# A change to a kernel

A Trainium2 kernel in raw Bass. Each change is traced through the code before it is run; then its result is given, and at the end why.

## The inputs

The reference program's inputs, by name, type and shape:

~~~text
L0_attn_x: float32 [8, 512, 128]
L0_attn_P_q: float32 [16, 128, 64]
L0_attn_P_k: float32 [16, 128, 64]
L0_attn_P_v: float32 [16, 128, 64]
L0_attn_P_o: float32 [16, 128, 64]
L0_ffn_Wqkv: float32 [6, 128, 3072]
L0_ffn_q_scale: float32 [6, 64]
L0_ffn_k_scale: float32 [6, 64]
L0_ffn_Wo: float32 [6, 1024, 128]
L0_ffn_ln_g: float32 [6, 128]
L0_ffn_ln_b: float32 [6, 128]
L0_ffn_W1: float32 [6, 128, 682]
L0_ffn_b1: float32 [6, 682]
L0_ffn_W2: float32 [6, 341, 128]
L0_ffn_b2: float32 [6, 128]
~~~

## The kernel

This version passes the check below. Parts that the changes do not touch are left out, as marked.

~~~python
from contextlib import ExitStack
import numpy as np
import concourse.bass as bass
from concourse import mybir
F32 = mybir.dt.float32
F32R = mybir.dt.float32r
BF16 = mybir.dt.bfloat16
ALU = mybir.AluOpType
ACT = mybir.ActivationFunctionType
AX = mybir.AxisListType
NB = 8
T = 512
D = 128
P = 128
MT = T // P
H = 16
DH = 64
DEPTH = 6
NI = DEPTH * NB
WIN = 32
G = 4
HG = H // G
CQ = HG * DH
# ... lines 24 to 27 left out
FCH = [(o, min(P, DI - o)) for o in range(0, DI, P)]
NF = len(FCH)
STEPS = H
NEG = -1e30
LN_EPS = 1e-5
def ge(engine, sem, count):
    if isinstance(count, int) and count <= 0:
        return
    engine.wait_ge(sem, count)
# ... lines 37 to 56 left out
def shifted_loads(sp, x_sh, X, batch, done):
    src, dst = tokens(X, batch).rearrange("p (m d) -> p m d", d=D), x_sh.rearrange("p (m d) -> p m d", d=D)
    half = D // 2
    sp.dma_start(dst[:, :, 0:half], src[:, :, 0:half]).then_inc(done, 16)
    sp.dma_start(dst[1:P, :, half:D], src[0:P - 1, :, half:D]).then_inc(done, 16)
    sp.dma_start(dst[0:1, 1:MT, half:D], src[P - 1:P, 0:MT - 1, half:D]).then_inc(done, 16)
def tokens(X, batch):
    return X[:, batch * T:(batch + 1) * T]
# ... lines 65 to 68 left out
def first_attention(nc, dram, X, ident, banks, w, A, S, X0, kept):
    with ExitStack() as ctx:
        sb = lambda name, shape, dt=F32: ctx.enter_context(nc.sbuf_tensor("f_" + name, shape, dt))
        sem = lambda name: ctx.enter_context(nc.semaphore("f_" + name))
# ... lines 73 to 91 left out
        raw = sb("raw", [P, G, 3 * CQ])
        st, ag = sb("st", [P, MT, 6]), sb("ag", [P, MT, 2])
        ve, rstd, mhalf = sb("ve", [P, MT]), sb("rstd", [P, MT]), sb("mhalf", [P, MT])
# ... lines 95 to 98 left out
        w_hi, w_lo, masks_made = (sem(n) for n in ("w_hi", "w_lo", "masks_made"))
        xh_ready, xl_ready = sem("xh_ready"), sem("xl_ready")
        y_ready, y_out = (sem(n) for n in ("y_ready", "y_out"))
# ... lines 102 to 104 left out
        sum_ready, stats_ready, aggr_ready, var_ready, rstd_ready, x_out = (sem(n) for n in ("sum_ready", "stats_ready", "aggr_ready", "var_ready", "rstd_ready", "x_out"))
        half_set, pad_made = sem("half_set"), sem("pad_made")
# ... lines 107 to 119 left out
        with nc.Block() as block:
            @block.sync
            def _(sp):
                sp.dma_start(xt_sb[:, 0, :], dram["xt"][:, 0:T]).then_inc(xt_loaded[0], 16)
                for dst, src, loaded in ((pw[0][:, :], "pq", wq_loaded), (pw[1][:, :], "pk", wk_loaded), (mask_f[:, :, :], "causal", mask_loaded),
                                         (pick_f[:, :, :], "pick", mask_loaded), (pw[2][:, :], "pv", wv_loaded)):
                    sp.dma_start(dst, dram[src]).then_inc(loaded, 16)
                sp.dma_start(xt_sb[:, 1, :], dram["xt"][:, T:2 * T]).then_inc(xt_loaded[1], 16)
                sp.dma_start(po_sb[:, :, :], dram["po"]).then_inc(wo_loaded, 16)
                sp.dma_start(X[:, :].rearrange("p (n d) -> p n d", d=D), dram["x"]).then_inc(x_loaded, 16)
                for dst, src in w.up_loads(dram, 0) + (w.down_load(dram, 0),) + (
                        (raw[:, :, :], dram["qkv"][0]), (w.scales[:, :, :], dram["scales"][0].partition_broadcast(P)),
                        (w.out[:, :, :], dram["wo"][0]), (A["tabs_c"][:, :, :, :], dram["rot_cos"]),
                        (A["tabs_s"][:, :, :, :], dram["rot_sin"]), (masks_f[:, :, :], dram["windows"])):
                    sp.dma_start(dst, src).then_inc(S["weights"], 16)
                for b in range(2, NB):
                    sp.wait_ge(xl_ready, b - 1)
                    sp.dma_start(xt_sb[:, b % 2, :], dram["xt"][:, b * T:(b + 1) * T]).then_inc(xt_loaded[b % 2], 16)
                for b in range(NB):
                    sp.wait_ge(x_out, b + 1)
                    sp.dma_start(tokens(X0, b), tokens(X, b)).then_inc(kept, 16)
                    if b == 0:
                        sp.wait_ge(pad_made, 1)
                        shifted_loads(sp, A["x_sh"], X, 0, S["x_loaded"])
                for done, count in ((x_loaded, 16), (wo_loaded, 16), (xt_loaded[0], 64), (xt_loaded[1], 64)):
                    sp.wait_ge(done, count)
            @block.tensor
            def _(pe):
                def step(b, j, odd):
# ... lines 149 to 171 left out
                    def projected():
                        if a:
# ... lines 174 to 178 left out
                            part, c = a.pos % 2, slice(a.pos // 2 * P, (a.pos // 2 + 1) * P)
# ... lines 180 to 223 left out
            def _(act):
                def high_w(n):
                    part, c = halves[n]
# ... lines 227 to 236 left out
                def step(b, j, odd):
# ... lines 238 to 241 left out
                    def projected():
                        if a:
                            pair, part = (a.k // 2) % 3, a.pos % 2
# ... lines 245 to 287 left out
            def _(pool):
# ... lines 289 to 291 left out
                def step(b, j, odd):
# ... lines 293 to 303 left out
                    def power(batch):
                        pool.wait_ge(var_ready, batch + 1)
                        pool.tensor_tensor(rstd[:, :], ve[:, :], mhalf[:, :], ALU.pow).then_inc(rstd_ready, 1)
# ... lines 307 to 312 left out
            def _(dve):
                def low_w(n):
                    part, c = halves[n]
                    dve.wait_ge(w_hi, (0, 2, 1, 3, 4, 5).index(n) + 1)
                    dve.tensor_tensor(wl[part][:, c], pw[part][:, c], wh[part][:, c].bitcast(F32), ALU.subtract).then_inc(w_lo, 1)
# ... lines 318 to 326 left out
                def step(b, j, odd):
# ... lines 328 to 331 left out
                    def maxima(turn):
                        if s:
                            for n, i, tile in tiles(s):
                                if n // 2 == turn:
                                    if n % 2 == 0:
                                        dve.wait_ge(logits_ready, 2 * s.k + turn + 1)
                                    ge(dve, exp_ready, 4 * (s.k - 2) + n + 1)
                                    dve.tensor_reduce(negmax[:, s.par, n:n + 1], p_s[tile % F_BANKS][:, 0:(i + 1) * P],
                                                      AX.X, ALU.max, negate=True).then_inc(max_ready, 1)
# ... lines 341 to 366 left out
                    def add(batch):
# ... lines 368 to 371 left out
                        dve.tensor_tensor(xn[:, :], tokens(X, batch), p_z[:, :], ALU.add).then_inc(sum_ready, 1)
                    def stats(batch):
                        dve.wait_ge(sum_ready, batch + 1)
                        statistics(dve, xn, st, ag, ve, stats_ready, aggr_ready, var_ready, batch)
# ... lines 376 to 396 left out
                    if 3 <= b < 7 and j == 1:
                        dve.wait_ge(S["w_hi"], b - 2)
                        low_weights(dve, A, raw[:, b - 3, :], b - 3).then_inc(S["w_lo"], 1)
# ... lines 400 to 405 left out
def statistics(dve, x, st, ag, ve, stats_ready, aggr_ready, var_ready, n):
    for i in range(MT):
        ins = dve.bn_stats(st[:, i, :], x[:, i * D:(i + 1) * D])
    ins.then_inc(stats_ready, 1)
    dve.wait_ge(stats_ready, n + 1)
    dve.memset(ve[:, :], 0.0)
    for i in range(MT):
        ins = dve.bn_aggr(ag[:, i, :], st[:, i, :])
    ins.then_inc(aggr_ready, 1)
    dve.wait_ge(aggr_ready, n + 1)
    dve.tensor_scalar(ve[:, :], ag[:, :, 1], LN_EPS, None, ALU.add).then_inc(var_ready, 1)
def normalise(dve, x, ag, rstd, rstd_ready, out, done, n):
    dve.wait_ge(rstd_ready, n + 1)
    for i in range(MT):
        ins = dve.tensor_scalar(out[:, i * D:(i + 1) * D], x[:, i * D:(i + 1) * D], ag[:, i, 0:1], rstd[:, i:i + 1],
                                ALU.subtract, ALU.mult)
    ins.then_inc(done, 1)
class Weights:
    def __init__(self, nc, ctx):
        sb = lambda name, shape: ctx.enter_context(nc.sbuf_tensor(name, shape, F32))
        self.scales = sb("w_scales", [P, 2, DH])
        self.out = sb("w_out", [P, 8, D])
        self.w1 = sb("w_w1", [P, 2 * DI])
        self.w2 = sb("w_w2", [P, 2, NF, D])
# ... lines 430 to 434 left out
NP = STEPS // 2
LAG_T, LAG_S, LAG_PT, LAG_O, LAG_Y = 2, 4, 6, 7, 7
P_BIAS, P_NORM, P_TURN, P_GATE, P_GATES, P_GELU, P_VALUES, P_X = 1, 1, 2, 3, 4, 5, 6, 7
# ... lines 438 to 447 left out
def prepared(n):
    if n == 0:
        return 0
    return n // NB + 1 if n % NB == 4 and n // NB + 1 < DEPTH else None
def layer_constants(nc, ctx):
    made = {}
    def sb(name, shape, dt=F32):
        made[name] = ctx.enter_context(nc.sbuf_tensor("a_" + name, shape, dt))
# ... lines 456 to 463 left out
def layer_buffers(nc, ctx, made):
    def sb(name, shape, dt=F32):
        made[name] = ctx.enter_context(nc.sbuf_tensor("a_" + name, shape, dt))
    sb("raw", [P, 2, 3 * CQ])
    sb("minus_half", [P, 4 * HG])
# ... lines 469 to 484 left out
    sb("PT", [P, 2, 8, P])
    sb("OT", [P, 2, 2, CQ])
    for n in ("w1h", "w1l"):
        sb(n, [P, 2, 2 * DI], F32R)
# ... lines 489 to 497 stand in the diff
    for n in ("gate", "h"):
        sb(n, [P, NF, T])
def layer_pads(nc, ctx, A):
    sem = lambda name: ctx.enter_context(nc.semaphore("c_" + name))
    zeroed, made = sem("zeroed"), sem("made")
    with nc.Block() as block:
        @block.gpsimd
        def _(pool):
            pool.memset(A["minus_half"][:, :], -0.5).then_inc(zeroed, 1)
            pool.memset(A["QK"][:, :, :, 0:WIN], 0.0).then_inc(zeroed, 1)
            pool.memset(A["PN"][:, :, :, :], 0.0).then_inc(zeroed, 1)
            pool.memset(A["h"][:, NF - 1, :], 1.0).then_inc(zeroed, 1)
            pool.wait_ge(zeroed, 4)
        @block.vector
        def _(dve):
            dve.memset(A["V_even"][0:WIN, :, 0, :], 0.0).then_inc(made, 1)
            dve.memset(A["f_sh"][0:1, D // 2:D], 0.0).then_inc(made, 1)
            dve.memset(A["gate"][:, NF - 1, :], 0.0).then_inc(made, 1)
            dve.wait_ge(made, 3)
def high_weights(act, A, raw, g):
    return act.activation(A["wh"][:, g, :], raw, ACT.Copy)
def low_weights(dve, A, raw, g):
    return dve.tensor_tensor(A["wl"][:, g, :], raw, A["wh"][:, g, :].bitcast(F32), ALU.subtract)
def rotation(dve, A, w, m):
    swap = lambda x: x.rearrange("p s (h f) -> p s h f", h=2)
# ... lines 523 to 529 stand in the diff
        A[n] for n in ("x_sh", "xh", "xl", "sq", "ssq", "ssqc", "rn", "u", "v", "r"))
    QK, V_even, V_odd, E, PN, negmax, esum, erec, PT, OT = (
        A[n] for n in ("QK", "V_even", "V_odd", "E", "PN", "negmax", "esum", "erec", "PT", "OT"))
# ... lines 533 to 544 stand in the diff
    def split_at(n, p):
        g = p // 2 - 1 if n % NB == NB - 1 and p in (2, 4, 6) else G - 1 if n % NB == 0 and n and p == 0 else None
        if g is None:
            return None
        last = n if g < G - 1 else n - 1
        layer = last // NB + 1
        return (layer, g, last * NP + 2 * g + 2) if layer < DEPTH else None
    up_column = lambda c, part: slice(DI * (1 - part) + FCH[c][0], DI * (1 - part) + FCH[c][0] + FCH[c][1])
    with nc.Block() as block:
        @block.sync
        def _(sp):
            moved = {}
            def move_values(a):
                name = f"v_moved{a.half}_{a.layer}"
                m = 2 * a.half
                sp.wait_ge(S["v_out"], a.k + 1)
                ge(sp, S[name], moved.get(name, 0))
                sp.dma_start(V_even[WIN:KW, a.g, m:m + 2, :], V_odd[0:64, a.g, m:m + 2, :]).then_inc(S[name], 16)
# ... lines 563 to 585 stand in the diff
                        load_raw(l, 0)
                        load_raw(l, 1)
                        ge(sp, S["rot"], MT * (l - 1))
                        sp.dma_start(w.scales[:, :, :], dram["scales"][l].partition_broadcast(P)).then_inc(S["scales"], 16)
                    if (i, p) in ((NB - 1, 3), (NB - 1, 5)):
                        load_raw(l, (p + 1) // 2)
                    if (i, p) == (2, 3):
                        sp.wait_ge(S["biased"], 2 * l)
                        sp.wait_ge(S["w1_lo"], l)
                        for dst, src in w.up_loads(dram, l):
                            sp.dma_start(dst, src).then_inc(S["w1"], 16)
                    if (i, p) == (3, 3):
                        ge(sp, S["down"], (l - 1) * NB)
                        dst, src = w.down_load(dram, l)
                        sp.dma_start(dst, src).then_inc(S["w2"], 16)
                for g in range(G):
                    back = n * NP + p - (2 * g + 2 + LAG_Y)
                    layer = back // (NB * NP) + 1
                    if back >= 0 and back % (NB * NP) == (NB - 1) * NP and layer < DEPTH:
                        sp.wait_ge(S["y"], back + 2 * g + 2)
                        ge(sp, S["wo"], 16 * (G * (layer - 1) + g))
                        sp.dma_start(w.out[:, 2 * g:2 * g + 2, :], dram["wo"][layer][:, 2 * g:2 * g + 2, :]).then_inc(S["wo"], 16)
# ... lines 608 to 613 stand in the diff
            sp.wait_ge(S["f_loaded"], 48 * NI)
            sp.wait_ge(S["wo"], 16 * G * (DEPTH - 1))
            for name in ("raw0", "raw1", "w1"):
                sp.wait_ge(S[name], 32 * (DEPTH - 1))
            for name in ("scales", "w2"):
                sp.wait_ge(S[name], 16 * (DEPTH - 1))
        @block.tensor
        def _(pe):
            def transpose_x(n):
# ... lines 623 to 626 left out
                for i in range(MT):
                    ins = pe.transpose(p_tb[:, i * P:(i + 1) * P], x_sh[:, i * P:(i + 1) * P], ident[:, :])
                ins.then_inc(S["xt"], 1)
            def turn(n):
                f = n - 2
                if 0 <= f < NI:
                    pe.wait_ge(S["normed"], f + 1)
                    ge(pe, S["h"], NF * f)
                    pe.wait_ge(S["qk_out0"], done(n, P_TURN, LAG_T))
# ... lines 636 to 642 stand in the diff
                    if bank is p_ta:
                        pe.wait_ge(S["qk_out0"], done(n, p, LAG_T))
                    else:
                        pe.wait_ge(S["pt_out1"], done(n, p, LAG_PT))
                    if part == 0:
                        if f % NB == 0 and c == 0:
# ... lines 649 to 659 stand in the diff
                    pe.matmul(bank[0:rows, :], w1h[:, l % 2, col], f_xl[:, :], start=False, stop=True).then_inc(S["up"], 1)
            def down(n):
                f = n - 3
                if 0 <= f < NI:
                    l = f // NB
                    if f % NB == 0:
                        ge(pe, S["w2"], 16 * l)
                    pe.wait_ge(S["h"], NF * (f + 1))
                    pe.wait_ge(S["qk_out1"], done(n, P_GELU, LAG_T))
                    ge(pe, S["gate"], NF * min(f + 2, NI))
                    for c in range(NF):
                        rows = FCH[c][1] + (c == NF - 1)
                        for i in range(MT):
                            ins = pe.matmul(p_tb[:, i * P:(i + 1) * P], h[0:rows, c, i * P:(i + 1) * P], w.w2[0:rows, l % 2, c, :],
                                            start=(c + i == 0), stop=(c == NF - 1), skip_group_check=True)
                    ins.then_inc(S["down"], 1)
            def shifts(n):
                l = prepared(n)
                if l is not None:
                    ge(pe, S["w1"], 32 * l)
                    ge(pe, S["pt_out1"], done(n, P_BIAS, LAG_PT))
# ... lines 681 to 685 left out
                    ins.then_inc(S["shift"], 1)
            def project(n, p, mm):
                a = pair_at(n, p, 0)
                if a:
                    if p == 0 and mm == 0:
                        pe.wait_ge(S["xl"], n + 1)
                    if a.first and a.half == 0 and mm == 0:
                        pe.wait_ge(S["w_lo"], G * a.layer + a.g + 1)
# ... lines 694 to 711 left out
            def transpose_qk(n, p, mm):
                t = pair_at(n, p, LAG_T)
                if t:
                    f = n - 2
                    pe.wait_ge(S[f"r{mm}"], t.k + 1)
                    ge(pe, S[f"pt_out{mm}"], done(n, p - (mm == 0), LAG_PT))
                    if n == 0:
                        ge(pe, S[f"qk_out{mm}"], t.k)
                    if mm == 1:
                        if p in (P_GATE, P_GATES):
                            ge(pe, S["gate"], NF * f + 1 + (p == P_GATES) if f >= 0 else 0)
                        if p == P_VALUES:
# ... lines 724 to 730 stand in the diff
                    ins.then_inc(S[f"qkt{mm}"], 1)
            def transpose_probs(n, p, hp):
                t = pair_at(n, p, LAG_PT)
                if t:
                    f = n - 2
                    pe.wait_ge(S[f"pn{hp}"], t.k + 1)
# ... lines 737 to 745 stand in the diff
                            ge(pe, S["gate"], NF * (f + 1))
                        if p == P_VALUES:
# ... lines 748 to 754 stand in the diff
                        ins = pe.transpose(p_t[hp][:, i * P:(i + 1) * P], PN[:, t.par, 2 * hp + i // 2, first:first + P], ident[:, :])
                    ins.then_inc(S[f"pt{hp}"], 1)
            def outputs(n, p):
                a, o = pair_at(n, p, 0), pair_at(n, p, LAG_O)
                if o:
                    group = o.group - o.layer * NB * G
                    pe.wait_ge(S["pt_out0"], o.k + 1)
                    pe.wait_ge(S["pt_out1"], o.k + 1)
                    pe.wait_ge(S[f"v_moved{o.half}_{o.layer}"], (group + 1) * 32)
                    if o.half:
                        pe.wait_ge(S[f"v_moved0_{o.layer}"], (group + 1) * 32)
                    pe.wait_ge(S["v_out"], a.k if a else NI * NP)
# ... lines 767 to 776 left out
            def logits(n, p):
                s = pair_at(n, p, LAG_S)
                if s:
                    pe.wait_ge(S["qk_out0"], s.k + 1)
                    pe.wait_ge(S["qk_out1"], s.k + 1)
# ... lines 782 to 799 left out
            def output_projection(n, p):
                y = pair_at(n, p, LAG_Y)
                if y:
# ... lines 803 to 807 left out
                    for mm in range(2):
                        i = 2 * y.half + mm
                        for hp in range(2):
                            ins = pe.matmul(p_y[:, i * P:(i + 1) * P], OT[:, y.par, hp, mm * P:(mm + 1) * P],
                                            w.out[:, 2 * y.g + hp, :], start=(y.pos + hp == 0 and i == 0),
                                            stop=(y.g == G - 1 and hp == 1), skip_group_check=True)
                    ins.then_inc(S["y"], 1)
            def cycle(n, p):
                project(n, p, 0)
                transpose_probs(n, p, 1)
                outputs(n, p)
                logits(n, p)
# ... lines 820 to 850 stand in the diff
                act.wait_ge(S["xt"], n + 1)
                ge(act, S["v"], (n - 1) * NP)
                act.activation(xh[:, n % 2, :], p_tb[:, :], ACT.Copy).then_inc(S["xh"], 1)
            def turned(n):
                f = n - 2
                if 0 <= f < NI:
                    act.wait_ge(S["turned"], f + 1)
                    ge(act, S["up"], 2 * NF * f)
                    act.activation(f_xh[:, :], p_ta[:, :], ACT.Copy).then_inc(S["f_xh"], 1)
            def gate_out(n, c, bank):
                f = n - 2
                if 0 <= f < NI:
                    rows = FCH[c][1]
                    act.wait_ge(S["up"], 2 * NF * f + c + 1)
                    ge(act, S["h"], NF * (f - 1) + c + 1)
                    if c == 0 and f % NB == 0:
                        act.wait_ge(S["biased"], 2 * (f // NB + 1))
                    act.activation(gate[0:rows, c, :], bank[0:rows, :], ACT.Identity,
                                   bias=bias[0:rows, f // NB % 2, 2 * c:2 * c + 1]).then_inc(S["gate"], 1)
            def gelu(n):
                f = n - 2
                if 0 <= f < NI:
                    act.wait_ge(S["gate"], NF * (f + 1))
                    act.activation(gate[:, :, :], gate[:, :, :], ACT.Gelu).then_inc(S["gelu"], 1)
            def split_up(n):
                l = prepared(n)
                if l is not None:
                    ge(act, S["w1"], 32 * l)
                    ge(act, S["up"], 2 * NF * NB * (l - 1))
                    act.activation(w1h[:, l % 2, :], w.w1[:, :], ACT.Copy, scale=w.cols[:, 0:1]).then_inc(S["w1_hi"], 1)
            def split_qkv(n, p):
                split = split_at(n, p)
                if split:
                    layer, g, count = split
                    act.wait_ge(S["v"], count)
                    act.wait_ge(S[f"raw{g % 2}"], 16 * (2 * (layer - 1) + g // 2 + 1))
                    high_weights(act, A, raw[:, g % 2, :], g).then_inc(S["w_hi"], 1)
# ... lines 888 to 922 left out
            def exps(n, p, hp, turn):
                s = pair_at(n, p, LAG_S)
                if s:
                    act.wait_ge(S["max"], s.k + 1)
                    ge(act, S[f"pn{hp}"], s.k - 1)
                    for i in (2 * turn, 2 * turn + 1):
# ... lines 929 to 931 left out
                    if turn:
                        ins.then_inc(S[f"exp{hp}"], 1)
            def cycle(n, p):
                probs(n, p, 1)
# ... lines 936 to 967 stand in the diff
                a = pair_at(n, p, 0)
                if a:
                    pool.wait_ge(S["red"], a.k + 1)
                    ge(pool, S["r0"], a.k - 1)
                    pool.tensor_tensor(rn[:, a.par, :], ssqc[:, a.par, :], minus_half[:, :], ALU.pow).then_inc(S["rn"], 1)
# ... lines 973 to 994 left out
            def cycle(n, p):
                power(n, p)
                probs(n, p, 0)
# ... lines 998 to 1008 stand in the diff
                dve.wait_ge(S["xh"], n + 1)
                dve.tensor_tensor(xl[:, n % 2, :], p_tb[:, :], xh[:, n % 2, :].bitcast(F32), ALU.subtract).then_inc(S["xl"], 1)
            def turned(n):
                f = n - 2
                if 0 <= f < NI:
                    dve.wait_ge(S["f_xh"], f + 1)
                    ge(dve, S["up"], 2 * NF * f)
                    dve.tensor_tensor(f_xl[:, :], p_ta[:, :], f_xh[:, :].bitcast(F32), ALU.subtract).then_inc(S["f_xl"], 1)
            def product(n, c, bank):
                f = n - 2
                if 0 <= f < NI:
                    rows = FCH[c][1]
                    dve.wait_ge(S["up"], 2 * NF * f + NF + c + 1)
                    dve.wait_ge(S["gelu"], f + 1)
                    ge(dve, S["down"], f)
                    dve.scalar_tensor_tensor(h[0:rows, c, :], bank[0:rows, :], bias[0:rows, f // NB % 2, 2 * c + 1:2 * c + 2],
                                             gate[0:rows, c, :], ALU.add, ALU.mult).then_inc(S["h"], 1)
            def feed_forward_out(n):
                f = n - 3
                if 0 <= f < NI:
                    dve.wait_ge(S["down"], f + 1)
                    out = tokens(X, f % NB)
                    dve.tensor_tensor(out, out, p_tb[:, :], ALU.add).then_inc(S["f_out"], 1)
            def stats(n):
                f = n - 2
                if 0 <= f < NI:
                    dve.wait_ge(S["f_loaded"], 48 * (f + 1))
                    statistics(dve, f_sh, st, ag, ve, S["stats"], S["aggr"], S["var"], f)
            def norm(n):
                f = n - 2
                if 0 <= f < NI:
                    ge(dve, S["turned"], f)
                    normalise(dve, f_sh, ag, rstd, S["rstd"], f_xn[:, :], S["normed"], f)
            def split_up(n):
                l = prepared(n)
                if l is not None:
                    dve.wait_ge(S["w1_hi"], l + 1)
                    dve.scalar_tensor_tensor(w1l[:, l % 2, :], w.w1[:, :], w.cols[:, 0:1], w1h[:, l % 2, :].bitcast(F32), ALU.mult,
                                             ALU.subtract).then_inc(S["w1_lo"], 1)
            def biases(n):
                l = prepared(n)
                if l is not None:
                    dve.wait_ge(S["shift"], l + 1)
                    for rows, cols in ((P, slice(0, 2 * NF - 2)), (FCH[-1][1], slice(2 * NF - 2, 2 * NF))):
                        dve.tensor_tensor(bias[0:rows, l % 2, cols], w.cols[0:rows, 2 + cols.start:2 + cols.stop], p_tb[0:rows, cols],
                                          ALU.add).then_inc(S["biased"], 1)
            def split_qkv(n, p):
                split = split_at(n, p)
                if split:
                    layer, g, count = split
                    dve.wait_ge(S["w_hi"], G * layer + g + 1)
                    low_weights(dve, A, raw[:, g % 2, :], g).then_inc(S["w_lo"], 1)
# ... lines 1061 to 1088 left out
            def add(n, p):
                a = pair_at(n, p, 0)
                if a:
                    dve.wait_ge(S["u_rot"], 2 * a.k + 2)
                    dve.wait_ge(S["v_rot1"], a.k + 1)
                    dve.tensor_tensor(u[:, a.par, :], u[:, a.par, :], v[:, :], ALU.add).then_inc(S["u"], 1)
                    if n % NB == NB - 1 and a.layer + 1 < DEPTH and a.g == G - 1:
                        dve.wait_ge(S["scales"], 16 * (a.layer + 1))
                        for mm in range(2):
                            rotation(dve, A, w, 2 * a.half + mm).then_inc(S["rot"], 1)
            def norms(n, p):
                a = pair_at(n, p, 0)
                if a:
# ... lines 1102 to 1104 left out
                    dve.tensor_reduce(ssq[:, a.par, :], sq[:, :].rearrange("p (h f) -> p h f", f=DH), AX.X,
                                      ALU.add).then_inc(S["summed"], 1)
# ... lines 1107 to 1119 left out
            def residual(n):
                b = n - 1
                if 0 <= b < NI:
                    dve.wait_ge(S["y"], (b + 1) * NP)
                    if b == 0:
# ... lines 1125 to 1148 stand in the diff
                clamp(n, p)
                sines(n, p, 1)
                if p == P_NORM:
                    norm(n)
# ... lines 1153 to 1207 stand in the diff
        ident = ctx.enter_context(nc.sbuf_tensor("ident", [P, P], F32))
        psum = ctx.enter_context(nc.psum_tensor("bank", [P, 8, 512], F32))
        banks = [psum[:, i, :] for i in range(8)]
        X0 = nc.dram_tensor("x0_kept", (P, NB * T), F32).ap()
        ident_loaded = ctx.enter_context(nc.semaphore("ident_loaded"))
        with nc.Block() as block:
            @block.sync
            def _(sp):
                sp.dma_start(ident[:, :], dram["ident"]).then_inc(ident_loaded, 16)
                sp.wait_ge(ident_loaded, 16)
        with ExitStack() as inner:
            w = Weights(nc, inner)
            A = layer_constants(nc, inner)
            S = semaphores(nc, inner, "a_", LAYER_SEMS)
            kept = inner.enter_context(nc.semaphore("kept"))
# ... lines 1223 to 1230 stand in the diff
    seen = (q <= k) & (k <= q + WIN)
    windows = np.stack([np.concatenate([seen & (k >= WIN)] + [seen] * 3, 1), np.concatenate([seen] * 4, 1)], 1)
    half = np.arange(0, DH, 2, dtype=f)
    inv = f(1) / f(10000.0) ** (half / f(DH))
    t = np.arange(T, dtype=f)
    freqs = np.concatenate([t[:, None] * inv[None]] * 2, 1)
    base = (half + f(0.4 * DH)) / f(1.4 * DH)
    scale = base[None] ** ((t - f(T // 2)) / f(WIN // 2))[:, None]
# ... lines 1239 to 1251 left out
def kernel(**inputs):
# ... lines 1253 to 1257 left out
    wo = x[f + "Wo"].reshape(DEPTH, 8, P, D).transpose(0, 2, 1, 3)
    scales = np.stack([x[f + "q_scale"], x[f + "k_scale"]], 1)
    w2 = np.zeros((DEPTH, NF * P, D), np.float32)
# ... lines 1261 to 1279 left out
    dram = {n[3:]: nc.dram_tensor(n, a.shape, F32, kind="ExternalInput").ap() for n, a in arrays.items()}
# ... lines 1281 to 1285 left out
~~~

## The check

Each version is built for the chip and then run in the instruction-level simulator with its race detector on. The run must end, and the outputs must be finite and agree with the reference within bounds. A version can fail by a data race, a semaphore race, a deadlock, NaN or inf, wrong values, a read of memory that it has not written, or a refusal by the build. The simulator fills memory that was never written with NaN and refuses most reads of bytes that still belong to an earlier tile.

## Change 1, to the kernel above

~~~diff
--- before.py
+++ after.py
@@ -489,9 +489,11 @@
     sb("bias", [P, 2, 2 * NF])
     for n in ("f_sh", "f_xn"):
         sb(n, [P, T])
-    sb("st", [P, MT, 6])
-    sb("ag", [P, MT, 2])
-    for n in ("ve", "rstd"):
+    for n in ("st", "z_st"):
+        sb(n, [P, MT, 6])
+    for n in ("ag", "z_ag"):
+        sb(n, [P, MT, 2])
+    for n in ("ve", "rstd", "z_ve", "z_rstd"):
         sb(n, [P, MT])
     for n in ("f_xh", "f_xl"):
         sb(n, [P, T], F32R)
@@ -523,7 +525,7 @@
     dve.tensor_tensor(A["rot_c"][:, m, :, :], A["tabs_c"][:, m, :, :], w.scales[:, :, :], ALU.mult)
     return dve.tensor_tensor(swap(A["rot_s"][:, m, :, :]), swap(A["tabs_s"][:, m, :, :]), swap(w.scales[:, :, :])[:, :, ::-1, :],
                              ALU.mult)
-def all_layers(nc, X, ident, psum, banks, A, w, dram, S, kept):
+def all_layers(nc, X, X0, out, ident, psum, banks, A, w, dram, S, kept):
     raw, wh, wl, rot_c, rot_s, masks, ident_b, minus_half = (
         A[n] for n in ("raw", "wh", "wl", "rot_c", "rot_s", "masks", "ident_b", "minus_half"))
     x_sh, xh, xl, sq, ssq, ssqc, rn, u, v, r = (
@@ -533,12 +535,13 @@
     w1h, w1l, bias, f_sh, f_xn, f_xh, f_xl, gate, h = (
         A[n] for n in ("w1h", "w1l", "bias", "f_sh", "f_xn", "f_xh", "f_xl", "gate", "h"))
     st, ag, ve, rstd = (A[n] for n in ("st", "ag", "ve", "rstd"))
+    z_st, z_ag, z_ve, z_rstd = (A[n] for n in ("z_st", "z_ag", "z_ve", "z_rstd"))
     p_qk, p_vo, p_ta, p_tb, p_y = banks[0:2], banks[2], banks[5], banks[6], banks[7]
     p_t = (p_ta, p_tb)
     p_s = psum[:, 3:5, 0:4 * KW]
     def every_iteration(engine, cycle):
-        for n in range(NI + 3):
-            for p in range(NP):
+        for n in range(NI + 1):
+            for p in range(NP if n < NI else LAG_Y):
                 cycle(n, p)
     def done(n, p, lag):
         return max(0, min(n * NP + p - lag + 1, NI * NP))
@@ -563,23 +566,39 @@
                 later = slice(m + 1, min(m + 3, MT))
                 sp.dma_start(V_even[0:WIN, a.g, later, :], V_odd[KW:P, a.g, later.start - 1:later.stop - 1, :]).then_inc(S[name], 16)
                 moved[name] = moved.get(name, 0) + 32
+            def shift(b):
+                sp.wait_ge(S["x_out"], b + 1)
+                ge(sp, S["normed"], b)
+                shifted_loads(sp, f_sh, X, b % NB, S["f_loaded"])
+            def load_x0(b):
+                sp.wait_ge(S["w_lo"], G * DEPTH)
+                sp.wait_ge(kept, 16 * NB)
+                ge(sp, S[f"stored{b % 2}"], 16 * (b // 2))
+                sp.dma_start(raw[:, b % 2, 0:T], tokens(X0, b)).then_inc(S[f"x0_loaded{b % 2}"], 16)
+            def store(b):
+                sp.wait_ge(S["z_out"], b + 1)
+                ge(sp, S[f"stored{b % 2}"], 16 * (b // 2))
+                sp.dma_start(out[:, b * MT:(b + 1) * MT, :],
+                             raw[:, b % 2, 0:T].rearrange("p (n d) -> p n d", d=D)).then_inc(S[f"stored{b % 2}"], 16)
             def load_raw(layer, g):
                 sp.wait_ge(S["w_lo"], G * layer + max(0, g - 1))
                 ge(sp, S[f"raw{g % 2}"], 16 * (2 * (layer - 1) + g // 2))
                 sp.dma_start(raw[:, g % 2, :], dram["qkv"][layer][:, g, :]).then_inc(S[f"raw{g % 2}"], 16)
             def cycle(n, p):
+                if p == P_X and n:
+                    shift(n - 1)
                 a = pair_at(n, p, 0)
                 if a:
                     move_values(a)
-                f = n - 2
-                if p == 0 and 0 <= f < NI:
-                    sp.wait_ge(S["x_out"], f + 1)
-                    ge(sp, S["normed"], f)
-                    shifted_loads(sp, f_sh, X, f % NB, S["f_loaded"])
                 if p == 1 and 1 <= n < NI - 1:
                     sp.wait_ge(S["xt"], n + 1)
                     ge(sp, S["f_out"], n + 2 - NB)
                     shifted_loads(sp, x_sh, X, (n + 1) % NB, S["x_loaded"])
+                if n >= NI - 4:
+                    if p == 1:
+                        load_x0(n - NI + 4)
+                    if p == 4:
+                        store(n - NI + 4)
                 l, i = n // NB + 1, n % NB
                 if l < DEPTH:
                     if (i, p) == (1, 2):
@@ -608,6 +627,15 @@
             sp.wait_ge(S["xt"], 1)
             shifted_loads(sp, x_sh, X, 1, S["x_loaded"])
             every_iteration(sp, cycle)
+            shift(NI - 1)
+            load_x0(5)
+            store(5)
+            load_x0(6)
+            load_x0(7)
+            store(6)
+            store(7)
+            for name in ("stored0", "stored1", "x0_loaded0", "x0_loaded1"):
+                sp.wait_ge(S[name], 16 * NB // 2)
             for name, count in moved.items():
                 sp.wait_ge(S[name], count)
             sp.wait_ge(S["x_loaded"], 48 * NI)
@@ -636,7 +664,7 @@
                     for i in range(MT):
                         ins = pe.transpose(p_ta[:, i * P:(i + 1) * P], f_xn[:, i * P:(i + 1) * P], ident[:, :])
                     ins.then_inc(S["turned"], 1)
-            def up(n, p, c, part, bank):
+            def up(n, p, c, part, bank, tail=False):
                 f = n - 2
                 if 0 <= f < NI:
                     l = f // NB
@@ -649,11 +677,13 @@
                             pe.wait_ge(S["w1_lo"], l + 1)
                         pe.wait_ge(S["f_xl"], f + 1)
                         ge(pe, S["xl"], min(n, NI))
-                        ge(pe, S["gate"], NF * f + c)
+                        ge(pe, S["gate"], NF * f + (c // 2 if tail else c))
+                        if tail:
+                            pe.wait_ge(S["f_out"], f)
                     else:
                         pe.wait_ge(S["gate"], NF * (f + 1))
                         ge(pe, S["f_out"], f)
-                        ge(pe, S["h"], NF * f + c)
+                        ge(pe, S["h"], NF * f + (c // 2 if tail else c))
                     col, rows = up_column(c, part), FCH[c][1]
                     pe.matmul(bank[0:rows, :], w1h[:, l % 2, col], f_xh[:, :], start=True, stop=False)
                     pe.matmul(bank[0:rows, :], w1l[:, l % 2, col], f_xh[:, :], start=False, stop=False)
@@ -724,7 +754,7 @@
                             ge(pe, S["h"], NF * f + 1 if f >= 0 else 0)
                         if p == P_X and n + 1 < NI:
                             pe.wait_ge(S["xl"], n + 2)
-                        if p == P_BIAS and prepared(n) is not None:
+                        if p == P_BIAS and n < NI and prepared(n) is not None:
                             pe.wait_ge(S["biased"], 2 * prepared(n) + 2)
                     for c in range(4):
                         ins = pe.transpose(p_t[mm][:, c * P:(c + 1) * P], r[:, t.par, mm * 512 + c * P:mm * 512 + (c + 1) * P], ident[:, :])
@@ -737,9 +767,9 @@
                     pe.wait_ge(S[f"qk_out{hp}"], done(n, p - hp, LAG_T))
                     if n == NI:
                         pe.wait_ge(S[f"pt_out{hp}"], t.k)
-                        if hp == 1 and p > P_GATE:
-                            pe.wait_ge(S["gate"], NF * f + p - P_GATE)
-                    if hp == 0:
+                        if hp == 1 and p == 1:
+                            pe.wait_ge(S["f_out"], f)
+                    if hp == 0 and n < NI:
                         if p == P_TURN:
                             ge(pe, S["f_xl"], f + 1)
                         if p == P_GATES:
@@ -748,7 +778,7 @@
                             ge(pe, S["h"], NF * f + 2 if f >= 0 else 0)
                         if p == P_X:
                             ge(pe, S["h"], NF * (f + 1))
-                    if hp == 1 and p == P_GELU + 1:
+                    if hp == 1 and p == P_GELU + 1 and n < NI:
                         ge(pe, S["f_out"], f)
                     for i in range(4):
                         first = KW if i % 2 else 0
@@ -820,31 +850,40 @@
                 transpose_qk(n, p, 0)
                 if p == P_BIAS:
                     shifts(n)
-                if p == P_GATE:
+                if p == P_GATE and n < NI:
                     up(n, p, 0, 0, p_tb)
                 if p == P_X and n + 1 < NI:
                     transpose_x(n + 1)
                 project(n, p, 1)
-                if p == P_TURN:
+                if p == P_TURN and n < NI:
                     turn(n)
-                if p == P_GATES:
+                if p == P_GATES and n < NI:
                     up(n, p, 1, 0, p_tb)
-                if p == P_VALUES:
+                if p == P_VALUES and n < NI:
                     up(n, p, 0, 1, p_tb)
                 if p == P_X:
                     up(n, p, 2, 1, p_ta)
                 values(n, p)
-                if p == P_GATES:
+                if p == P_GATES and n < NI:
                     up(n, p, 2, 0, p_ta)
-                if p == P_VALUES:
+                if p == P_VALUES and n < NI:
                     up(n, p, 1, 1, p_ta)
                 transpose_qk(n, p, 1)
                 output_projection(n, p)
                 transpose_probs(n, p, 0)
-                if p == P_GELU:
+                if p == (P_GELU if n < NI else 0):
                     down(n)
+            def last_feed_forward(f):
+                n = f + 2
+                turn(n)
+                for part in range(2):
+                    for c in range(NF):
+                        up(n, P_X, c, part, p_t[1 - c % 2], tail=True)
+                down(n + 1)
             transpose_x(0)
             every_iteration(pe, cycle)
+            last_feed_forward(NI - 2)
+            last_feed_forward(NI - 1)
         @block.scalar
         def _(act):
             def high_x(n):
@@ -936,32 +975,40 @@
                 outputs(n, p)
                 squares(n, p, 0)
                 queries_and_keys(n, p, 0)
-                if p == P_GATE:
+                if p == P_GATE and n < NI:
                     gate_out(n, 0, p_tb)
                 if p == P_X and n + 1 < NI:
                     high_x(n + 1)
                 squares(n, p, 1)
-                if p == P_TURN:
+                if p == P_TURN and n < NI:
                     turned(n)
-                if p == P_GATES:
+                if p == P_GATES and n < NI:
                     gate_out(n, 1, p_tb)
                 exps(n, p, 0, 0)
                 exps(n, p, 0, 1)
-                if p == P_GATES:
+                if p == P_GATES and n < NI:
                     gate_out(n, 2, p_ta)
                 queries_and_keys(n, p, 1)
                 values(n, p)
                 probs(n, p, 0)
                 exps(n, p, 1, 0)
                 exps(n, p, 1, 1)
-                if p == P_GELU:
+                if p == P_GELU and n < NI:
                     gelu(n)
-                if p == 0:
+                if p == 0 and n < NI:
                     split_up(n)
                 split_qkv(n, p)
+            def last_feed_forward(f):
+                n = f + 2
+                turned(n)
+                for c in range(NF):
+                    gate_out(n, c, p_t[1 - c % 2])
+                gelu(n)
             act.activation(A["first_exp"][:, :], minus_half[:, 0:1], ACT.Exp)
             high_x(0)
             every_iteration(act, cycle)
+            last_feed_forward(NI - 2)
+            last_feed_forward(NI - 1)
         @block.gpsimd
         def _(pool):
             def power(n, p):
@@ -998,11 +1045,21 @@
                 probs(n, p, 1)
                 units(n, p, 1)
                 units(n, p, 0)
-                f = n - 2
-                if p == 0 and 0 <= f < NI:
-                    pool.wait_ge(S["var"], f + 1)
-                    pool.tensor_tensor(rstd[:, :], ve[:, :], minus_half[:, 0:MT], ALU.pow).then_inc(S["rstd"], 1)
+                if p == 0 and n >= 2:
+                    deviation(n - 2)
+                if p == 2 and n >= NI - 4:
+                    last_deviation(n - NI + 4)
+            def deviation(f):
+                pool.wait_ge(S["var"], f + 1)
+                pool.tensor_tensor(rstd[:, :], ve[:, :], minus_half[:, 0:MT], ALU.pow).then_inc(S["rstd"], 1)
+            def last_deviation(b):
+                pool.wait_ge(S["z_var"], b + 1)
+                pool.tensor_tensor(z_rstd[:, :], z_ve[:, :], minus_half[:, 0:MT], ALU.pow).then_inc(S["z_rstd"], 1)
             every_iteration(pool, cycle)
+            last_deviation(5)
+            deviation(NI - 1)
+            last_deviation(6)
+            last_deviation(7)
         @block.vector
         def _(dve):
             def low_x(n):
@@ -1125,24 +1182,32 @@
                         dve.wait_ge(kept, 16 * NB)
                     out = tokens(X, b % NB)
                     dve.tensor_tensor(out, out, p_y[:, :], ALU.add).then_inc(S["x_out"], 1)
+            def last_stats(b):
+                dve.wait_ge(S[f"x0_loaded{b % 2}"], 16 * (b // 2 + 1))
+                dve.wait_ge(S["f_out"], NI - NB + b + 1)
+                dve.tensor_tensor(tokens(X, b), tokens(X, b), raw[:, b % 2, 0:T], ALU.add).then_inc(S["z_sum"], 1)
+                dve.wait_ge(S["z_sum"], b + 1)
+                statistics(dve, tokens(X, b), z_st, z_ag, z_ve, S["z_stats"], S["z_aggr"], S["z_var"], b)
+            def last_norm(b):
+                normalise(dve, tokens(X, b), z_ag, z_rstd, S["z_rstd"], raw[:, b % 2, 0:T], S["z_out"], b)
             def cycle(n, p):
                 if p == P_X:
                     residual(n)
                 maxima(n, p)
-                if p == P_VALUES:
+                if p == P_VALUES and n < NI:
                     product(n, 0, p_tb)
                 if p == P_X and n + 1 < NI:
                     low_x(n + 1)
                 cosines(n, p, 0)
-                if p == P_TURN:
+                if p == P_TURN and n < NI:
                     turned(n)
-                if p == P_VALUES:
+                if p == P_VALUES and n < NI:
                     product(n, 1, p_ta)
                 if p == P_X:
                     product(n, 2, p_ta)
                 sines(n, p, 0)
                 norms(n, p)
-                if p == P_BIAS:
+                if p == P_BIAS and n < NI:
                     split_up(n)
                     biases(n)
                 cosines(n, p, 1)
@@ -1153,55 +1218,40 @@
                 reciprocals(n, p, 0)
                 if p == 0:
                     stats(n)
-                if p == P_GELU:
+                if p == (P_GELU if n < NI else 0):
                     feed_forward_out(n)
+                if p == 3 and n >= NI - 4:
+                    last_norm(n - NI + 4)
                 reciprocals(n, p, 1)
                 add(n, p)
+                if p == 2 and n >= NI - 4:
+                    last_stats(n - NI + 4)
                 split_qkv(n, p)
             low_x(0)
             every_iteration(dve, cycle)
+            residual(NI)
+            turned(NI)
+            last_stats(5)
+            last_norm(5)
+            for c in range(NF):
+                product(NI, c, p_t[1 - c % 2])
+            stats(NI + 1)
+            norm(NI + 1)
+            feed_forward_out(NI + 1)
+            last_stats(6)
+            turned(NI + 1)
+            last_norm(6)
+            for c in range(NF):
+                product(NI + 1, c, p_t[1 - c % 2])
+            feed_forward_out(NI + 2)
+            last_stats(7)
+            last_norm(7)
 LAYER_SEMS = ("xt xh xl x_loaded f_loaded qk_out0 qk_out1 pt0 pt1 pt_out0 pt_out1 v_out o_out o y pn0 pn1 exp0 exp1 logits r0 r1 "
               "qkt0 qkt1 sq0 sq1 qk v max red u u_rot rec0 rec1 rn v_rot0 v_rot1 summed x_out weights w_hi w_lo raw0 raw1 scales "
-              "wo w1 w2 w1_hi w1_lo shift biased rot normed turned f_xh f_xl up gate gelu h down f_out var rstd stats "
+              "x0_loaded0 x0_loaded1 stored0 stored1 z_sum z_stats z_aggr z_var z_rstd z_out wo w1 w2 w1_hi w1_lo shift biased rot normed turned f_xh f_xl up gate gelu h down f_out var rstd stats "
               "aggr").split() + [f"v_moved{i}_{layer}" for i in range(2) for layer in range(DEPTH)]
 def semaphores(nc, ctx, prefix, names):
     return {n: ctx.enter_context(nc.semaphore(prefix + n)) for n in names}
-def last_norm(nc, X, X0, out):
-    with ExitStack() as ctx:
-        sb = lambda name, shape: ctx.enter_context(nc.sbuf_tensor("n_" + name, shape, F32))
-        sem = lambda name: ctx.enter_context(nc.semaphore("n_" + name))
-        y, x0 = sb("y", [P, NB, T]), sb("x0", [P, NB, T])
-        x0_loaded, sum_ready = sem("x0_loaded"), sem("sum_ready")
-        st, ag = sb("st", [P, NB, MT, 6]), sb("ag", [P, NB, MT, 2])
-        ve, rstd, minus_half = sb("ve", [P, NB, MT]), sb("rstd", [P, NB, MT]), sb("minus_half", [P, MT])
-        stats_ready, aggr_ready, var_ready, rstd_ready, y_ready, half_set, stored = (
-            sem(n) for n in ("stats_ready", "aggr_ready", "var_ready", "rstd_ready", "y_ready", "half_set", "stored"))
-        with nc.Block() as block:
-            @block.vector
-            def _(dve):
-                for b in range(NB + 1):
-                    if b < NB:
-                        dve.wait_ge(x0_loaded, 16)
-                        dve.tensor_tensor(X[:, b * T:(b + 1) * T], X[:, b * T:(b + 1) * T], x0[:, b, :],
-                                          ALU.add).then_inc(sum_ready, 1)
-                        dve.wait_ge(sum_ready, b + 1)
-                        statistics(dve, X[:, b * T:(b + 1) * T], st[:, b], ag[:, b], ve[:, b], stats_ready, aggr_ready, var_ready, b)
-                    if b:
-                        normalise(dve, X[:, (b - 1) * T:b * T], ag[:, b - 1], rstd[:, b - 1], rstd_ready, y[:, b - 1, :], y_ready, b - 1)
-            @block.gpsimd
-            def _(pool):
-                pool.memset(minus_half[:, :], -0.5).then_inc(half_set, 1)
-                pool.wait_ge(half_set, 1)
-                for b in range(NB):
-                    pool.wait_ge(var_ready, b + 1)
-                    pool.tensor_tensor(rstd[:, b, :], ve[:, b, :], minus_half[:, :], ALU.pow).then_inc(rstd_ready, 1)
-            @block.sync
-            def _(sp):
-                sp.dma_start(x0[:, :, :], X0.rearrange("p (b t) -> p b t", b=NB)).then_inc(x0_loaded, 16)
-                for b in range(NB):
-                    sp.wait_ge(y_ready, b + 1)
-                    sp.dma_start(out[:, b * MT:(b + 1) * MT, :], y[:, b, :].rearrange("p (n d) -> p n d", d=D)).then_inc(stored, 16)
-                sp.wait_ge(stored, 16 * NB)
 def build(nc, dram, out):
     with ExitStack() as ctx:
         X = ctx.enter_context(nc.sbuf_tensor("X", [P, NB * T], F32))
@@ -1223,8 +1273,7 @@
             first_attention(nc, dram, X, ident, banks, w, A, S, X0, kept)
             layer_buffers(nc, inner, A)
             layer_pads(nc, inner, A)
-            all_layers(nc, X, ident, psum, banks, A, w, dram, S, kept)
-        last_norm(nc, X, X0, out)
+            all_layers(nc, X, X0, out, ident, psum, banks, A, w, dram, S, kept)
 def tables():
     f = np.float32
     q, k = np.arange(P)[:, None] % 64, np.arange(KW)[None]
~~~

### Trace

**Step 1. The hunks in order.**
- Buffers: z_st, z_ag, z_ve, z_rstd are added in SBUF beside st, ag, ve, rstd.
- `all_layers` also takes X0 and out. `every_iteration` now ends at n = NI with p in 0..6, where it ran n up to NI+2 with all p.
- SP: `shift`, `load_x0` and `store` are added. The f_sh load moves from (n, 0) to (n-1, P_X). Tail loads and stores use raw slots 0 and 1 with x0_loaded0/1 and stored0/1.
- PE `up`: a `tail` flag changes the gate and h counts and adds an f_out wait.
- PE transposes: n < NI guards, and f_out replaces gate at n == NI.
- PE cycle: ff work is guarded by n < NI, `down(n)` moves to p = 0 at n = NI, and `last_feed_forward` runs twice after the loop.
- ACT: the same guards, and a tail with turned, gate_out, gelu.
- Pool: `deviation` and `last_deviation` on rstd and z_rstd.
- DVE: `last_stats`, `last_norm`, guards and a long tail on X, raw, and the p_ta and p_tb banks.
- Ten new semaphores. The old `last_norm` function and its call are removed.

**Step 2. Loop range.** NI = 48 and NP = 8. The last pair index is 383. With lag 7 it falls at 390 = 48*8 + 6, so p 0..6 at n = 48 is exactly enough. Only P_X = 7 work is lost there. `residual(NI)` and `shift(NI - 1)` are called after the loop, which restores those two.

**Step 3. The earlier f_sh load.** `shift(b)` at (b+1, 7) waits `S["x_out"], b + 1` and normed >= b. DVE runs `residual(b+1)` at the start of that cycle, and it needs y = 8(b+1), last given by PE at (b+1, 6). Normed b comes from norm at (b+1, 1), which follows the statistics of the old f_sh. b = 0: x_out 1, normed 0. b = 46 at (47, 7): x_out 47, normed 46. The tail's b = 47: x_out 48 from `residual(NI)`, normed 47 from (48, 1). Only one f_sh load is in flight at a time.

**Step 4. Is raw free for X0?** `load_x0(b)` runs at (44+b, 1) for b = 0..4 and waits w_lo >= 24. First attention gives 4 and the five later layers give 20, the last at (40, 0). Each low split follows its high split, so ACT's read of raw is over as well. `kept` 128 means that all of X0 has landed. The row is 512 of 768 elements, within the slot. For b = 2, stored0 >= 16 orders the reuse of slot 0, and b = 7 needs stored1 >= 48. Four loads and four stores per parity give 64, equal to `16 * NB // 2`. Each parity has one DMA in flight per semaphore, as the Trainium skill's DMA page asks. No race is found here.

**Step 5. The z chain.** b = 0 at n = 44: `last_stats` waits x0_loaded0 16 and f_out 41, where f = 40 was finished at (43, 5). The add gives z_sum, which DVE waits on. Statistics give z_var 1, Pool at (44, 2) gives z_rstd 1, `last_norm` at (44, 3) writes raw and gives z_out 1, and SP stores at (44, 4). b = 3 needs f_out 44 from (46, 5). b = 4 at n = 48 needs f_out 45 from (47, 5).
Could `memset(z_ve)` overtake Pool's read of it? `last_norm(b-1)` waits z_rstd b and stands before `last_stats(b)` on DVE. That closes it. Operands are SBUF float32 of matching shapes, and Pool touches no PSUM. The four buffers add about 160 bytes per partition. The total cannot be formed from the printed lines.

**Step 6. Banks in the tail `up`.** `p_t[1 - c % 2]` gives p_tb for c = 0, p_ta for c = 1, p_tb for c = 2 (taking NF as 3; DI is left out). For gates, c = 0 is covered by pt_out1 384 and f_out f, c = 1 by f_xl f+1, which frees the turned x in p_ta, and c = 2 by gate 3f+1. For values, c = 0 has gate 3(f+1) and c = 2 has h 3f+1. The c//2 counts therefore cover the previous reader of each bank.

**Step 7. `down` at n = NI, p = 0.** The function is untouched by the diff. No hunk covers it, and the hunk offsets before and after it are both 30. It says:
`f = n - 3`, `pe.wait_ge(S["h"], NF * (f + 1))`, `ge(pe, S["gate"], NF * min(f + 2, NI))`.
A middle trip, n = 20 at P_GELU: f = 17, gate >= 19 NF. gate_out at P_GATE and P_GATES of n = 20 handles f = 18 and brings gate to 19 NF. Met.
n = 47 at P_GELU: f = 44, gate >= 46 NF. gate_out(47) is for f = 45 and gives 46 NF. Met.
n = 48 at p = 0: f = 45, gate >= NF * min(47, 48) = 47 NF (141 for NF = 3). Who raises gate above 46 NF? Only `gate_out` increments S["gate"]. Every loop call to it now carries `n < NI`, so the counts of f = 46 come only from ACT's `last_feed_forward(NI - 2)`.

**Step 8. Can ACT get there without PE?** That tail opens with `turned(48)`, which waits `S["turned"], 47`. PE raises it in `turn(48)`. In the PE cycle `turn` is guarded by n < NI, so it runs only in PE's own tail, after the whole loop. `gate_out(48, ...)` also waits up > 2*NF*46, also from PE's tail. PE stands at (48, 0) before both. The instruction stream is in order, so PE waits for a gate that depends on PE instructions behind the wait. This is a closed cycle, independent of timing and of the value of NF.

**Step 9. A second instance.** `last_feed_forward(46)` calls `down(49)`: f = 46, gate >= NF * 48 = 144. Gate would be 47 NF = 141, and the rest comes from `gate_out(49)`, whose `up` follows that down. The same cycle would recur. `down(50)` has min(49, 48) = 48 and is met.

**Step 10. Other engines.** DVE at (48, 0) reaches `feed_forward_out(48)`, waiting `S["down"], 46`, which never comes. Neither SP nor Pool increments gate. Nothing breaks the cycle. DVE tail: stats(49), norm(49), feed_forward_out(49) match Pool's order last_deviation(5), deviation(47), last_deviation(6). No fault is seen there.

**Step 11. Weighing.** The new raw, X and z accesses are ordered by the printed waits, and no race is found before n = 48. The certain fault is PE's gate wait in `down(48)`, a count left from the schedule in which the next batch's gates preceded this down. The forecast is that the run stops at iteration 48 with PE, ACT and DVE waiting on each other. A space refusal remains only a small possibility.

Verdict before the run: it deadlocks (chance of passing: 3 in 100).

### Result

The version deadlocked.

~~~text
DeadlockException: Deadlock detected!
simulate(): machine quiescent with 6 timeline(s) still parked — deadlock:
  Core 0: ACT waits for PE, PE waits for ACT.
  Core 0: ACT is stuck at I-69102 (EventSemaphore, just before kernel.py:932): a_pt1 (Sem109) is 379 and must be >= 380. PE I-52559 (Matmult, kernel.py:785) would add 1, but comes 18 instructions after I-52539, where PE is stuck; 4 more instructions would add to it.
  Core 0: PE is stuck at I-52539 (EventSemaphore, just before kernel.py:703): a_qk_out1 (Sem107) is 383 and must be >= 384. ACT I-69120 (Activation, kernel.py:953) would add 1, but comes 13 instructions after I-69102, where ACT is stuck.
  Core 0: PL is stuck at I-75831 (EventSemaphore, just before kernel.py:1027): a_rec1 (Sem134) is 380 and must be >= 381. DVE I-89036 (Reciprocal, kernel.py:1176) would add 1, but comes 2 instructions after I-89033, where DVE is stuck; 3 more instructions would add to it.
  Core 0: SP is stuck at I-12211 (EventSemaphore, just before kernel.py:581): a_z_out (Sem155) is 4 and must be >= 5. DVE I-89087 (TensorScalarPtr, kernel.py:420) would add 1, but comes 39 instructions after I-89033, where DVE is stuck; 3 more instructions would add to it.
  Core 0: DVE is stuck at I-89033 (TensorTensor, kernel.py:1088): a_down (Sem172) is 45 and must be >= 46. PE I-52551 (Matmult, kernel.py:703) would add 1, but comes 12 instructions after I-52539, where PE is stuck; 2 more instructions would add to it.
~~~

## Trying a fix

PE stops in `down(48)`, now called at p = 0, with `a_qk_out1` at 383 against 384. `done(n, P_GELU, LAG_T)` gives min(48*8 + 5 - 2 + 1, 384) = 384. With lag 2, (48, 0) transposes pair 382, so 383 is all that exists; pair 383 follows at (48, 1). ACT waits there for `a_pt1` 380, which PE gives only after this wait. The moved call kept its old position in the count. The gate count of step 7, NF * 47, is the next wait in the same function and would stop PE too; step 9's NF * 48 is its second instance. A repair can count qk_out1 at p = 0 and cap gate at batches already gated. The h wait covers both tail readers of `p_tb`.

~~~diff
--- before.py
+++ after.py
@@ -696,6 +696,6 @@
                         ge(pe, S["w2"], 16 * l)
                     pe.wait_ge(S["h"], NF * (f + 1))
-                    pe.wait_ge(S["qk_out1"], done(n, P_GELU, LAG_T))
-                    ge(pe, S["gate"], NF * min(f + 2, NI))
+                    pe.wait_ge(S["qk_out1"], done(n, P_GELU if n < NI else 0, LAG_T))
+                    ge(pe, S["gate"], NF * min(f + 2, NI - 2))
                     for c in range(NF):
                         rows = FCH[c][1] + (c == NF - 1)
~~~

At (48, 0) the waits become qk_out1 383 and gate 46 NF, both already given; h 46 NF comes after every product of f = 45. DVE then raises f_out to 46, for which `transpose_probs` waits at (48, 1) before `p_tb` is written again. In the tail, h orders each `down` after the products. Earlier iterations keep their counts. The remaining risk is a race or a wait in the tail that the deadlock hid, since none of it has run. Chance of passing: 82 in 100.

The patched version passed the check.

The run confirms that both lowered counts suffice, but they were run together, so neither changed line is proven alone, and the patched version was not run on a chip. The patch cures the fault and gives up no part of the change: `down` stays at p = 0. From n = 48 on the gate wait adds no order, since h NF * (f + 1) already implies that many gates through gelu. No other printed place needs mending.

## Why change 1 failed

A wait can be met only if the increment it counts does not depend on an instruction behind that wait in the same engine's stream. The rule follows from the in-order stream and the code, and the message shows it. Before the change `down(48)` stood at (48, 5), after the last transposes of queries and keys and after that iteration's `gate_out` calls, so both counts could be met. A chip would hang too, because no timing changes the order in PE's stream.

The trace in hindsight. The forecast of a deadlock was right, but its blocking wait was not the one met first. Step 7 came closest by looking into `down` at (48, 0) for counts left from the old slot. Its quotation skipped the qk_out1 line between the h and gate waits.

Step 11 is false in "The certain fault is PE's gate wait in `down(48)`": PE stops one wait earlier. Its forecast of "PE, ACT and DVE waiting on each other" is also too wide: the message has only ACT and PE waiting for each other, with DVE waiting behind PE. The gate arithmetic of steps 7 to 9 recounts correctly: 141 wanted against 138 at `down(48)`, then 144 against 141 at `down(49)`, for NF = 3. By the code both are real faults behind the first; neither was reached in the failing run, and the patched version's cap at 46 NF removes both. ACT had not yet reached the `turned(48)` of step 8.

The result confirms step 10's DVE wait on down 46. Step 6 took NF = 3 with DI left out.

To carry over. When a call moves to an earlier slot of a software pipeline, evaluate every wait inside it, in program order, at the new slot. Any count fitted to the old slot may depend on work that the same engine issues only later.
